# A change to a kernel

A Trainium2 kernel in Tile for eight cores. Each change is traced through the code before it is run; then its result is given, and at the end why.

## The inputs

From the reference program:

~~~python
kernel_name = 'mk_seq_postln_d1_jaxref_r8_d3b959'
~~~

The reference program's inputs, by name, type and shape, before any split over the cores:

~~~text
L0_attn_x: bfloat16 [16, 512, 128]
L0_attn_wq: bfloat16 [128, 1024]
L0_attn_wk_down: bfloat16 [128, 64]
L0_attn_wv_down: bfloat16 [128, 64]
L0_attn_wk_up: bfloat16 [32, 128]
L0_attn_wv_up: bfloat16 [32, 128]
L0_attn_wo: bfloat16 [1024, 128]
L0_ffn_w1_w: bfloat16 [512, 128]
L0_ffn_w1_s: bfloat16 [512]
L0_ffn_w2_w: bfloat16 [512, 128]
L0_ffn_w2_s: bfloat16 [512]
L0_ffn_h1_w: bfloat16 [512, 512]
L0_ffn_h1_s: bfloat16 [512]
L0_ffn_h2_w: bfloat16 [512, 512]
L0_ffn_h2_s: bfloat16 [512]
L0_ffn_w3_w: bfloat16 [128, 512]
L0_ffn_w3_s: bfloat16 [128]
~~~

## The kernel

This version passes the check below.

~~~python
import concourse.bass as bass
import concourse.tile as tile
from concourse import mybir
from concourse.libnrt import (
    PhysicalAddress,
    get_dma_mask_from_physical,
    logical_to_physical_core_id,
)
from concourse.masks import make_identity
BF = mybir.dt.bfloat16
F32 = mybir.dt.float32
ACT = mybir.ActivationFunctionType
ALU = mybir.AluOpType
ET = mybir.EngineType
X = mybir.AxisListType.X
def input_shard_spec():
    return {"L0_attn_x": (("core_a", "core_b", "hbm"), None, None)}
def kernel(tc, ins, outs):
    nc = tc.nc
    out = outs[0]
    x = ins["L0_attn_x"]
    B, T, D, H, G, L = 2, 512, 128, 8, 2, 32
    SC = 128 ** -0.5
    from contextlib import ExitStack
    with ExitStack() as es:
        cp = es.enter_context(tc.tile_pool(name="const", bufs=1))
        wk = es.enter_context(tc.tile_pool(name="work", bufs=2))
        big = es.enter_context(tc.tile_pool(name="big", bufs=2, space=bass.MemoryType.PSUM))
        sm = es.enter_context(tc.tile_pool(name="sm", bufs=4, space=bass.MemoryType.PSUM))
        def ct(shape, dt, name):
            return cp.tile(shape, dt, name=name)
        x_nat = [ct([128, 4, 128], BF, f"xn{b}") for b in range(B)]
        wq = [ct([128, 512], BF, f"wq{g}") for g in range(G)]
        wku = ct([32, 128], BF, "wku")
        wvu = ct([32, 128], BF, "wvu")
        wkd = ct([128, 64], BF, "wkd")
        wvd = ct([128, 64], BF, "wvd")
        wo = ct([128, 8, 128], BF, "wo")
        w1 = ct([128, 4, 128], BF, "w1")
        w2 = ct([128, 4, 128], BF, "w2")
        h1 = ct([128, 4, 512], BF, "h1")
        h2 = ct([128, 4, 512], BF, "h2")
        w3 = ct([128, 512], BF, "w3")
        sc_bf = ct([128, 17], BF, "scbf")
        sy, sa = nc.sync, nc.scalar
        sy.dma_start(out=x_nat[0][:], in_=x[0].rearrange("(p t) d -> p t d", t=4))
        sa.dma_start(out=wkd[:], in_=ins["L0_attn_wk_down"][:, :])
        sy.dma_start(out=wq[0][:], in_=ins["L0_attn_wq"][:, 0:512])
        sa.dma_start(out=wku[:], in_=ins["L0_attn_wk_up"][:, :])
        sy.dma_start(out=wvd[:], in_=ins["L0_attn_wv_down"][:, :])
        sy.dma_start(out=wq[1][:], in_=ins["L0_attn_wq"][:, 512:1024])
        sy.dma_start(out=x_nat[1][:], in_=x[1].rearrange("(p t) d -> p t d", t=4))
        sy.dma_start(out=wvu[:], in_=ins["L0_attn_wv_up"][:, :])
        sy.dma_start(out=w1[:], in_=ins["L0_ffn_w1_w"].rearrange("(p t) i -> p t i", t=4))
        sy.dma_start(out=w2[:], in_=ins["L0_ffn_w2_w"].rearrange("(p t) i -> p t i", t=4))
        sy.dma_start(out=h1[:], in_=ins["L0_ffn_h1_w"].rearrange("(p t) i -> p t i", t=4))
        for k, nm in enumerate(["w1_s", "w2_s", "h1_s", "h2_s"]):
            sy.dma_start(out=sc_bf[:, 4 * k:4 * k + 4], in_=ins["L0_ffn_" + nm].rearrange("(p t) -> p t", t=4))
        sy.dma_start(out=sc_bf[:, 16:17], in_=ins["L0_ffn_w3_s"].rearrange("(p t) -> p t", t=1))
        sy.dma_start(out=wo[:], in_=ins["L0_attn_wo"].rearrange("(h e) m -> e h m", h=8))
        sy.dma_start(out=h2[:], in_=ins["L0_ffn_h2_w"].rearrange("(p t) i -> p t i", t=4))
        sy.dma_start(out=w3[:], in_=ins["L0_ffn_w3_w"][:, :])
        warm = ct([128, 512], BF, "warm")
        nc.vector.memset(warm[:], 0.0)
        ident = ct([128, 128], BF, "ident")
        make_identity(nc, ident[:])
        wps = sm.tile([128, 512], F32, name="wps", tag="sm")
        def keep_warm(n, w=128):
            for _ in range(n):
                nc.tensor.matmul(wps[:, 0:w], lhsT=warm[:, 0:128], rhs=warm[:, 0:w], start=True, stop=True)
        V = ct([128, B, 4, G, 33], BF, "V")
        nc.gpsimd.memset(V[:, :, :, :, 32:33], 1.0)
        nhalf = ct([128, 4], F32, "nhalf")
        nc.gpsimd.memset(nhalf[:], -0.5)
        s_f = ct([128, 17], F32, "sf")
        def evac(eng, dst, src):
            if eng == "a":
                nc.scalar.copy(dst, src)
            else:
                nc.vector.tensor_copy(dst, src)
        def transpose4(dst, srcs, np_=128, eng="v"):
            ps = sm.tile([128, 4, 128], BF, name="tp", tag="sm")
            for k, s in enumerate(srcs):
                nc.tensor.transpose(ps[:, k, 0:np_], s, ident[0:np_, 0:np_])
            evac(eng, dst, ps[:, 0:len(srcs), 0:np_])
        xT = [ct([128, 512], BF, f"xT{b}") for b in range(B)]
        def do_xT(b, engs="vv"):
            xv = xT[b][:].rearrange("d (p t) -> d t p", t=4)
            pss = [sm.tile([128, 2, 128], BF, name="tpx", tag="sm") for _ in range(2)]
            for t in range(4):
                nc.tensor.transpose(pss[t // 2][:, t % 2, :], x_nat[b][:, t, :], ident[:])
            for hf in range(2):
                evac(engs[hf], xv[:, 2 * hf:2 * hf + 2, :], pss[hf][:])
        wkdT = ct([32, G, 128], BF, "wkdT")
        Wk = ct([128, G, 128], BF, "Wk")
        def do_wkdT():
            ps = sm.tile([32, G, 128], BF, name="pswk", tag="sm")
            for g in range(G):
                nc.tensor.transpose(ps[:, g, :], wkd[:, 32 * g:32 * g + 32], ident[:])
            nc.vector.tensor_copy(wkdT[:], ps[:])
        def do_Wk(eng="v"):
            ps = sm.tile([128, G, 128], F32, name="psW", tag="sm")
            for g in range(G):
                nc.tensor.matmul(ps[:, g, :], lhsT=wkdT[:, g, :], rhs=wku[:], start=True, stop=True)
            evac(eng, Wk[:], ps[:])
        qT = [[ct([128, 4, 512], BF, "qT00")]]
        kT = [[ct([128, 512], BF, "kT00")]]
        def do_k(b, g, eng="v"):
            ps = sm.tile([128, 512], F32, name="psk", tag="sm")
            nc.tensor.matmul(ps[:], lhsT=Wk[:, g, :], rhs=xT[b][:], start=True, stop=True)
            evac(eng, kT[b][g][:], ps[:])
        def do_q(b, g, h, eng="v"):
            ps = sm.tile([128, 512], F32, name="psq", tag="sm")
            nc.tensor.matmul(ps[:], lhsT=wq[g][:, 128 * h:128 * h + 128], rhs=xT[b][:], start=True, stop=True)
            evac(eng, qT[b][g][:, h, :], ps[:])
        wqT = ct([128, 8, 128], BF, "wqT")
        wkuT = ct([128, 1, 32], BF, "wkuT")
        A = [ct([128, 128], BF, f"A{g}") for g in range(G)]
        wkr = ct([128, G, 4, 32], BF, "wkr")
        qa = {(b, g): ct([128, 512], BF, f"qa{b}{g}") for b, g in [(0, 1), (1, 0), (1, 1)]}
        kr = {k: ct([128, 512], BF, f"kr{k[0]}{k[1]}") for k in qa}
        def do_wqT(g, eng="v"):
            transpose4(wqT[:, 4 * g:4 * g + 4, :], [wq[g][:, 128 * k:128 * k + 128] for k in range(4)], eng=eng)
        def do_A(g, eng="v"):
            ps = sm.tile([128, 128], F32, name="psA", tag="sm")
            for h in range(4):
                nc.tensor.matmul(ps[:, 32 * h:32 * h + 32], lhsT=wqT[:, 4 * g + h, :], rhs=wkuT[:, 0, :], start=True, stop=True)
            evac(eng, A[g][:], ps[:])
        def do_kr(b, g, eng="v"):
            ps = sm.tile([128, 512], F32, name="psk", tag="sm")
            nc.tensor.matmul(ps[:], lhsT=wkr[:, g, :, :].rearrange("d c l -> d (c l)"), rhs=xT[b][:], start=True, stop=True)
            evac(eng, kr[b, g][:], ps[:])
        def do_qa(b, g, eng="v"):
            ps = sm.tile([128, 512], F32, name="psq", tag="sm")
            nc.tensor.matmul(ps[:], lhsT=A[g][:], rhs=xT[b][:], start=True, stop=True)
            evac(eng, qa[b, g][:], ps[:])
        def do_v(b):
            ps = sm.tile([128, 4, G, 32], F32, name="psv", tag="sm")
            for j in range(4):
                nc.tensor.matmul(ps[:, j, :, :].rearrange("p g l -> p (g l)"), lhsT=xT[b][:, 128 * j:128 * j + 128], rhs=wvd[:], start=True, stop=True)
            nc.vector.tensor_copy(V[:, b, :, :, 0:32], ps[:])
        ynT = [[ct([128, 512], BF, f"ynT{b}{g}") for g in range(G)] for b in range(B)]
        halves = [(b, g, hp) for b in range(B) for g in range(G) for hp in range(2)]
        WID = [512, 384, 384]
        P = {}
        def score(k, jj):
            b, g, hp = halves[k]
            if hp == 0:
                P[b, g, jj] = wk.tile([128, 4, WID[jj]], BF, name=f"P{jj}")
            pt = P[b, g, jj]
            ps = big.tile([128, 2, 512], F32, name="ps", tag="big")
            for j, o in ([(jj, 0)] if jj < 2 else [(2, 0), (3, 256)]):
                for c in range(2):
                    h = 2 * hp + c
                    if (b, g) == (0, 0):
                        lhsT, rhs = kT[b][g][:, 128 * j:128 * j + 128], qT[b][g][:, h, 128 * j:512]
                    else:
                        rows = slice(32 * h, 32 * h + 32)
                        lhsT, rhs = kr[b, g][rows, 128 * j:128 * j + 128], qa[b, g][rows, 128 * j:512]
                    nc.tensor.matmul(ps[:, c, o:o + 512 - 128 * j], lhsT=lhsT, rhs=rhs, start=True, stop=True)
            nc.scalar.activation(pt[:, 2 * hp:2 * hp + 2, :], ps[:, :, 0:WID[jj]], ACT.Exp, scale=SC)
            if jj < 2:
                v = pt[:, 2 * hp:2 * hp + 2, 0:128]
                pat = [[0, 2], [1, 128]]
                nc.gpsimd.affine_select(out=v, in_=v, pattern=pat, compare_op=ALU.is_ge, fill=0.0, base=0, channel_multiplier=-1)
            else:
                for o in (0, 256):
                    v = pt[:, 2 * hp:2 * hp + 2, o:o + 128]
                    nc.gpsimd.affine_select(out=v, in_=v, pattern=[[0, 2], [1, 128]], compare_op=ALU.is_ge, fill=0.0, base=0, channel_multiplier=-1)
        YN = {}
        YP = {}
        ND = {(k, r): 2 if k < 4 else 4 for k in range(7) for r in ((0, 1, 2), (3,))}
        def pv_mm(k, rows):
            b, g, hp = halves[k]
            if k not in YP:
                yb = sm.tile([128, 512], F32, name="yp", tag="sm")
                YP[k] = yb[:, 0:264].rearrange("p (i c l) -> p i c l", i=4, c=2), yb
            yp, yb = YP[k]
            for _ in range(ND.get((k, rows), 0)):
                nc.tensor.matmul(yb[:, 384:512], lhsT=warm[:, 0:128], rhs=warm[:, 0:128], start=True, stop=True)
            for i in rows:
                for c in range(2):
                    for j in range(i + 1):
                        jj = min(j, 2)
                        o = 128 * (i - j) + (256 if j == 3 else 0)
                        nc.tensor.matmul(yp[:, i, c, :], lhsT=P[b, g, jj][:, 2 * hp + c, o:o + 128],
                                         rhs=V[:, b, j, g, :], start=(j == 0), stop=(j == i))
        def pv_norm(k):
            b, g, hp = halves[k]
            if hp == 0:
                YN[b, g] = wk.tile([128, 4, 4, 32], BF, name="yn")
            yp = YP[k][0]
            rs = wk.tile([128, 4, 2, 1], F32, name="rs")
            nc.vector.reciprocal(rs[:], yp[:, :, :, 32:33])
            nc.vector.tensor_tensor(YN[b, g][:, :, 2 * hp:2 * hp + 2, :], yp[:, :, :, 0:32], rs[:].broadcast_to([128, 4, 2, 32]), ALU.mult)
        def pva(k):
            pv_mm(k, (0, 1, 2))
        def pvb(k):
            pv_mm(k, (3,))
            pv_norm(k)
        def pv(k):
            pva(k)
            pvb(k)
        def yT(b, g):
            tp = sm.tile([128, 4, 128], BF, name="tpy", tag="sm")
            for i in range(4):
                nc.tensor.transpose(tp[:, i, :], YN[b, g][:, i, :, :].rearrange("p h l -> p (h l)"), ident[:])
            nc.vector.tensor_copy(ynT[b][g][:], tp[:].rearrange("p i q -> p (i q)"))
        Bm = ct([128, G, 128], BF, "Bm")
        wvuT = ct([128, 1, 32], BF, "wvuT")
        def do_Bm0():
            transpose4(wvuT[:], [wvu[:]], 32)
        def do_Bm1():
            ps = sm.tile([128, G, 128], F32, name="psB", tag="sm")
            for g in range(G):
                for h in range(4):
                    nc.tensor.matmul(ps[32 * h:32 * h + 32, g, :], lhsT=wvuT[:, 0, :], rhs=wo[:, 4 * g + h, :], start=True, stop=True)
            nc.vector.tensor_copy(Bm[:], ps[:])
        def ln_stats(ps, n, how):
            st = wk.tile([128, 4, 6], F32, name="st")
            mv = wk.tile([128, 4, 2], F32, name="mv")
            rstd = wk.tile([128, 4], F32, name="rstd")
            ve = wk.tile([128, 4], F32, name="ve")
            for t in range(n):
                nc.vector.bn_stats(st[:, t, :], ps[:, t, :])
            for t in range(n):
                nc.vector.bn_aggr(mv[:, t, :], st[:, t, :])
            nc.vector.tensor_scalar(ve[:, 0:n], mv[:, 0:n, 1], 1e-5, None, ALU.add)
            if how == "pool":
                nc.gpsimd.tensor_tensor(rstd[:, 0:n], ve[:, 0:n], nhalf[:, 0:n], ALU.pow)
            else:
                nc.scalar.activation(rstd[:, 0:n], ve[:, 0:n], ACT.Sqrt)
                nc.vector.reciprocal(rstd[:, 0:n], rstd[:, 0:n])
            return ps, n, mv, rstd
        def ln_apply(dst, st):
            ps, n, mv, rstd = st
            for t in range(n):
                nc.vector.tensor_scalar(dst[:, t, :], ps[:, t, :], mv[:, t, 0:1], rstd[:, t:t + 1], ALU.subtract, ALU.mult)
        LN = {}
        z = [ct([128, 4, 128], BF, f"z{b}") for b in range(B)]
        zT = [ct([128, 4, 128], BF, f"zT{b}") for b in range(B)]
        PSO = {}
        def wo_mm(b, ts):
            if b not in PSO:
                PSO[b] = sm.tile([128, 4, 128], F32, name="pso", tag="sm")
            for t in ts:
                nc.tensor.matmul(PSO[b][:, t, :], lhsT=xT[b][:].rearrange("c (p t) -> c t p", t=4)[:, t, :], rhs=ident[:], start=True, stop=False)
                for g in range(G):
                    nc.tensor.matmul(PSO[b][:, t, :], lhsT=ynT[b][g][:].rearrange("c (p t) -> c t p", t=4)[:, t, :], rhs=Bm[:, g, :],
                                     start=False, stop=(g == 1))
        def wo_ln(b):
            LN[b] = ln_stats(PSO[b], 4, "pool")
        def do_zT(b, eng="v"):
            transpose4(zT[b][:], [z[b][:, t, :] for t in range(4)], eng=eng)
        w1T = ct([128, 4, 128], BF, "w1T")
        w2T = ct([128, 4, 128], BF, "w2T")
        h1T = ct([128, 4, 4, 128], BF, "h1T")
        h2T = ct([128, 4, 4, 128], BF, "h2T")
        w3T = ct([128, 4, 128], BF, "w3T")
        w3s = ct([128, 512], BF, "w3s")
        def do_scales():
            nc.gpsimd.tensor_copy(s_f[:], sc_bf[:])
            nc.gpsimd.tensor_scalar(w3s[:], w3[:], s_f[:, 16:17], None, ALU.mult)
        def do_w12(i, eng="v"):
            d, s = [(w1T, w1), (w2T, w2)][i]
            transpose4(d[:], [s[:, t, :] for t in range(4)], eng=eng)
        def do_h(hT, hn, ob, eng="v"):
            v = hn[:, ob, :].rearrange("o (p t) -> o t p", t=4)
            transpose4(hT[:, :, ob, :], [v[:, t, :] for t in range(4)], eng=eng)
        def do_w3(eng="v"):
            v = w3s[:].rearrange("o (p t) -> o t p", t=4)
            transpose4(w3T[:], [v[:, t, :] for t in range(4)], eng=eng)
        hA = [ct([128, 4, 512], BF, f"hA{b}") for b in range(B)]
        hB = [ct([128, 4, 512], BF, f"hB{b}") for b in range(B)]
        hC = [ct([128, 4, 512], BF, f"hC{b}") for b in range(B)]
        L0 = {}
        def ffn0_mm(b, t, pool):
            zz = zT[b][:].rearrange("d t p -> d (t p)")
            if pool is big:
                ps = big.tile([128, 2, 512], F32, name="pab", tag="big")
                pa, pb = ps[:, 0, :], ps[:, 1, :]
            else:
                pa = sm.tile([128, 512], F32, name="pa", tag="sm")[:]
                pb = sm.tile([128, 512], F32, name="pb", tag="sm")[:]
            nc.tensor.matmul(pa, lhsT=w1T[:, t, :], rhs=zz, start=True, stop=True)
            nc.tensor.matmul(pb, lhsT=w2T[:, t, :], rhs=zz, start=True, stop=True)
            g1 = wk.tile([128, 512], BF, name="g1")
            nc.scalar.activation(g1[:], pa, ACT.Silu, scale=s_f[:, t:t + 1])
            L0[b, t] = pb, g1
        def ffn0_gate(b, t):
            pb, g1 = L0[b, t]
            nc.vector.scalar_tensor_tensor(hA[b][:, t, :], pb, s_f[:, 4 + t:5 + t], g1[:], ALU.mult, ALU.mult)
        HP = {}
        def ffn_mm(b, src, hT, op):
            ps = HP[b, op] = big.tile([128, 2, 512], F32, name="psh", tag="big")
            for c in range(2):
                for t in range(4):
                    nc.tensor.matmul(ps[:, c, :], lhsT=hT[:, t, 2 * op + c, :], rhs=src[:, t, :], start=(t == 0), stop=(t == 3))
        def ffn_act(b, dst, so, op):
            for c in range(2):
                ob = 2 * op + c
                nc.scalar.activation(dst[:, ob, :], HP[b, op][:, c, :], ACT.Gelu, scale=s_f[:, so + ob:so + ob + 1])
        def ffn_s(b, src, dst, hT, so, c0, c1, obs):
            for ob in obs:
                ps = sm.tile([128, c1 - c0], F32, name="pss", tag="sm")
                for t in range(4):
                    nc.tensor.matmul(ps[:], lhsT=hT[:, t, ob, :], rhs=src[:, t, c0:c1], start=(t == 0), stop=(t == 3))
                nc.scalar.activation(dst[:, ob, c0:c1], ps[:], ACT.Gelu, scale=s_f[:, so + ob:so + ob + 1])
        def ffn_h(b, src, dst, hT, so, c0=0, c1=512, ops=(0, 1)):
            for op in ops:
                ps = big.tile([128, 2, 512], F32, name="psh", tag="big")
                for c in range(2):
                    ob = 2 * op + c
                    for t in range(4):
                        nc.tensor.matmul(ps[:, c, 0:c1 - c0], lhsT=hT[:, t, ob, :], rhs=src[:, t, c0:c1], start=(t == 0), stop=(t == 3))
                for c in range(2):
                    ob = 2 * op + c
                    nc.scalar.activation(dst[:, ob, c0:c1], ps[:, c, 0:c1 - c0], ACT.Gelu, scale=s_f[:, so + ob:so + ob + 1])
        ob_ = [ct([128, 4, 128], BF, f"o{b}") for b in range(B)]
        PS3 = {}
        def ffn3(b, t0, t1):
            ps = PS3[b, t0] = sm.tile([128, t1 - t0, 128], F32, name="ps3", tag="sm")
            for t in range(t0, t1):
                nc.tensor.matmul(ps[:, t - t0, :], lhsT=zT[b][:, t, :], rhs=ident[:], start=True, stop=False)
                for kb in range(4):
                    nc.tensor.matmul(ps[:, t - t0, :], lhsT=hC[b][:, kb, 128 * t:128 * t + 128], rhs=w3T[:, kb, :], start=False, stop=(kb == 3))
        def ln3(b, t0, t1, how):
            LN[b, t0] = ln_stats(PS3[b, t0], t1 - t0, how)
        recv = ct([128, B, 8, 512], BF, "recv")
        ov = out.rearrange("(r b) (p t) d -> b p r (t d)", b=B, t=4)
        chunks = [(0, 0, 512), (1, 0, 256), (1, 256, 512)]
        def gather(cc, cs):
            for arm in tc.SwitchCoreId([ET.Pool, ET.SP]):
                rank = arm.logical % 8
                base = arm.logical - rank
                par = arm.node_id_4 & 1
                if rank == 0:
                    n = 0
                    for r in range(1, 8):
                        n += bin(get_dma_mask_from_physical(
                            logical_to_physical_core_id(base + r, par, trn_type="TRN2"), arm.pa.phys)).count("1")
                    if cs[0] == 0:
                        cc.wait_entry_barrier(synchronizes=[recv[:]])
                    for c in cs:
                        b, f0, f1 = chunks[c]
                        nc.sync.dma_start(out=ov[b, :, 0, f0:f1], in_=ob_[b][:].rearrange("p t d -> p (t d)")[:, f0:f1])
                        cc.wait_inc(cc.sems[c], n, acquire=[recv[:, b, :, f0:f1]])
                        nc.sync.dma_start(out=ov[b, :, 1:8, f0:f1], in_=recv[:, b, 1:8, f0:f1])
                else:
                    tgt = PhysicalAddress.from_phys(logical_to_physical_core_id(base, par, trn_type="TRN2"))
                    mask = get_dma_mask_from_physical(arm.pa.phys, tgt.phys)
                    for c in cs:
                        b, f0, f1 = chunks[c]
                        cc.remote_dma(recv[:, b, rank, f0:f1], ob_[b][:].rearrange("p t d -> p (t d)")[:, f0:f1], remote_sem=cc.sems[c],
                                      pid=tgt.pnc, routing_id=tgt.rid, dma_engine_mask=mask)
        with tc.collective(replica_groups=[list(range(8))], shared_outs=[recv[:]], sems=len(chunks)) as cc, \
                tc.manual_schedule(engines={ET.PE, ET.Activation, ET.DVE, ET.Pool}):
            keep_warm(4, 512)
            do_xT(0, "av")
            do_wkdT()
            keep_warm(2)
            do_q(0, 0, 0, "v")
            do_Wk("a")
            do_q(0, 0, 1, "v")
            do_k(0, 0, "a")
            keep_warm(4)
            nc.gpsimd.tensor_copy(wkr[:], wkd[:].rearrange("d (g o l) -> d g o l", g=2, o=1).broadcast_to([128, 2, 4, 32]))
            F = {
                0: lambda: (do_q(0, 0, 2), do_q(0, 0, 3, "a")),
                1: lambda: (transpose4(wkuT[:], [wku[:]], 32), do_wqT(1)),
                2: lambda: (do_A(1), do_kr(0, 1)),
                3: lambda: (do_v(0), do_qa(0, 1)),
                4: lambda: pva(0),
                5: lambda: pvb(0),
                6: lambda: (do_xT(1), do_wqT(0)),
                7: lambda: pva(1),
                8: lambda: (pvb(1), do_A(0)),
                9: lambda: (do_kr(1, 0), yT(0, 0)),
                10: lambda: (do_qa(1, 0), do_v(1)),
                11: lambda: (pva(2), do_scales()),
                12: lambda: (pvb(2), do_w12(0), do_Bm0()),
                13: lambda: pva(3),
                14: lambda: pvb(3),
                15: lambda: (do_kr(1, 1), do_qa(1, 1)),
                16: lambda: (yT(0, 1), do_Bm1()),
                17: lambda: wo_mm(0, (0, 1)),
                18: lambda: (wo_mm(0, (2, 3)), wo_ln(0)),
                19: lambda: do_w12(1),
                20: lambda: pva(4),
                21: lambda: (pvb(4), ln_apply(z[0], LN[0])),
                22: lambda: pva(5),
                23: lambda: (pvb(5), do_zT(0)),
            }
            for k in range(8):
                for jj in range(3):
                    score(k, jj)
                    F[3 * k + jj]()
            ffn0_mm(0, 0, big)
            pv_mm(6, (0, 1, 2))
            pv_mm(6, (3,))
            ffn0_mm(0, 1, big)
            pv_mm(7, (0, 1, 2, 3))
            ffn0_gate(0, 0)
            pv_norm(6)
            ffn0_gate(0, 1)
            do_h(h1T, h1, 0, "a")
            ffn0_mm(0, 2, big)
            yT(1, 0)
            pv_norm(7)
            ffn0_mm(0, 3, big)
            do_h(h1T, h1, 1, "a")
            ffn0_gate(0, 2)
            yT(1, 1)
            do_h(h1T, h1, 2, "a")
            ffn0_gate(0, 3)
            wo_mm(1, (0, 1, 2, 3))
            do_h(h1T, h1, 3)
            wo_ln(1)
            ffn_mm(0, hA[0], h1T, 0)
            ffn_act(0, hB[0], 8, 0)
            do_h(h2T, h2, 0)
            do_h(h2T, h2, 1)
            ln_apply(z[1], LN[1])
            ffn_mm(0, hA[0], h1T, 1)
            ffn_act(0, hB[0], 8, 1)
            do_h(h2T, h2, 2)
            do_h(h2T, h2, 3)
            do_zT(1)
            do_w3("a")
            ffn0_mm(1, 0, sm)
            ffn0_mm(1, 1, sm)
            ffn0_gate(1, 0)
            ffn0_gate(1, 1)
            ffn_mm(0, hB[0], h2T, 0)
            ffn0_mm(1, 2, sm)
            ffn0_mm(1, 3, sm)
            ffn0_gate(1, 2)
            ffn0_gate(1, 3)
            ffn_mm(0, hB[0], h2T, 1)
            ffn_act(0, hC[0], 12, 0)
            ffn_act(0, hC[0], 12, 1)
            ffn_s(1, hA[1], hB[1], h1T, 8, 0, 256, (0, 1, 2, 3))
            ffn3(0, 0, 4)
            ln3(0, 0, 4, "pool")
            ffn_s(1, hA[1], hB[1], h1T, 8, 256, 512, (0, 1, 2, 3))
            ln_apply(ob_[0], LN[0, 0])
            gather(cc, [0])
            ffn_s(1, hB[1], hC[1], h2T, 12, 0, 256, (0, 1, 2, 3))
            ffn_s(1, hB[1], hC[1], h2T, 12, 256, 512, (0, 1))
            ffn3(1, 0, 2)
            ln3(1, 0, 2, "pool")
            ffn_s(1, hB[1], hC[1], h2T, 12, 256, 512, (2, 3))
            ln_apply(ob_[1][:, 0:2, :], LN[1, 0])
            ffn3(1, 2, 4)
            ln3(1, 2, 4, "act")
            ln_apply(ob_[1][:, 2:4, :], LN[1, 2])
            gather(cc, [1, 2])
~~~

## The check

Each version is built for the chip and then run in the instruction-level simulator with its race detector on. The run must end, and the outputs must be finite and agree with the reference within bounds. A version can fail by a data race, a semaphore race, a deadlock, NaN or inf, wrong values, a read of memory that it has not written, or a refusal by the build. The simulator fills memory that was never written with NaN and refuses most reads of bytes that still belong to an earlier tile. Tile gives a tile its slot at its first write; tiles of one tag take their slots in the order in which the code first writes them, while other ready work may be reordered; a deadlock over slots is found when the kernel is built.

## Change 1, to the kernel above

~~~diff
--- before.py
+++ after.py
@@ -30,7 +30,8 @@
         def ct(shape, dt, name):
             return cp.tile(shape, dt, name=name)
         x_nat = [ct([128, 4, 128], BF, f"xn{b}") for b in range(B)]
-        wq = [ct([128, 512], BF, f"wq{g}") for g in range(G)]
+        wq_all = ct([128, 1024], BF, "wq")
+        wq = [wq_all[:, 0:512], wq_all[:, 512:1024]]
         wku = ct([32, 128], BF, "wku")
         wvu = ct([32, 128], BF, "wvu")
         wkd = ct([128, 64], BF, "wkd")
@@ -45,10 +46,10 @@
         sy, sa = nc.sync, nc.scalar
         sy.dma_start(out=x_nat[0][:], in_=x[0].rearrange("(p t) d -> p t d", t=4))
         sa.dma_start(out=wkd[:], in_=ins["L0_attn_wk_down"][:, :])
-        sy.dma_start(out=wq[0][:], in_=ins["L0_attn_wq"][:, 0:512])
+        sy.dma_start(out=wq[0], in_=ins["L0_attn_wq"][:, 0:512])
         sa.dma_start(out=wku[:], in_=ins["L0_attn_wk_up"][:, :])
         sy.dma_start(out=wvd[:], in_=ins["L0_attn_wv_down"][:, :])
-        sy.dma_start(out=wq[1][:], in_=ins["L0_attn_wq"][:, 512:1024])
+        sy.dma_start(out=wq[1], in_=ins["L0_attn_wq"][:, 512:1024])
         sy.dma_start(out=x_nat[1][:], in_=x[1].rearrange("(p t) d -> p t d", t=4))
         sy.dma_start(out=wvu[:], in_=ins["L0_attn_wv_up"][:, :])
         sy.dma_start(out=w1[:], in_=ins["L0_ffn_w1_w"].rearrange("(p t) i -> p t i", t=4))
@@ -83,9 +84,10 @@
             for k, s in enumerate(srcs):
                 nc.tensor.transpose(ps[:, k, 0:np_], s, ident[0:np_, 0:np_])
             evac(eng, dst, ps[:, 0:len(srcs), 0:np_])
-        xT = [ct([128, 512], BF, f"xT{b}") for b in range(B)]
+        xT_all = ct([128, B, 512], BF, "xT")
+        xT = [xT_all[:, b, :] for b in range(B)]
         def do_xT(b, engs="vv"):
-            xv = xT[b][:].rearrange("d (p t) -> d t p", t=4)
+            xv = xT[b].rearrange("d (p t) -> d t p", t=4)
             pss = [sm.tile([128, 2, 128], BF, name="tpx", tag="sm") for _ in range(2)]
             for t in range(4):
                 nc.tensor.transpose(pss[t // 2][:, t % 2, :], x_nat[b][:, t, :], ident[:])
@@ -107,11 +109,11 @@
         kT = [[ct([128, 512], BF, "kT00")]]
         def do_k(b, g, eng="v"):
             ps = sm.tile([128, 512], F32, name="psk", tag="sm")
-            nc.tensor.matmul(ps[:], lhsT=Wk[:, g, :], rhs=xT[b][:], start=True, stop=True)
+            nc.tensor.matmul(ps[:], lhsT=Wk[:, g, :], rhs=xT[b], start=True, stop=True)
             evac(eng, kT[b][g][:], ps[:])
         def do_q(b, g, h, eng="v"):
             ps = sm.tile([128, 512], F32, name="psq", tag="sm")
-            nc.tensor.matmul(ps[:], lhsT=wq[g][:, 128 * h:128 * h + 128], rhs=xT[b][:], start=True, stop=True)
+            nc.tensor.matmul(ps[:], lhsT=wq[g][:, 128 * h:128 * h + 128], rhs=xT[b], start=True, stop=True)
             evac(eng, qT[b][g][:, h, :], ps[:])
         wqT = ct([128, 8, 128], BF, "wqT")
         wkuT = ct([128, 1, 32], BF, "wkuT")
@@ -128,11 +130,11 @@
             evac(eng, A[g][:], ps[:])
         def do_kr(b, g, eng="v"):
             ps = sm.tile([128, 512], F32, name="psk", tag="sm")
-            nc.tensor.matmul(ps[:], lhsT=wkr[:, g, :, :].rearrange("d c l -> d (c l)"), rhs=xT[b][:], start=True, stop=True)
+            nc.tensor.matmul(ps[:], lhsT=wkr[:, g, :, :].rearrange("d c l -> d (c l)"), rhs=xT[b], start=True, stop=True)
             evac(eng, kr[b, g][:], ps[:])
         def do_qa(b, g, eng="v"):
             ps = sm.tile([128, 512], F32, name="psq", tag="sm")
-            nc.tensor.matmul(ps[:], lhsT=A[g][:], rhs=xT[b][:], start=True, stop=True)
+            nc.tensor.matmul(ps[:], lhsT=A[g][:], rhs=xT[b], start=True, stop=True)
             evac(eng, qa[b, g][:], ps[:])
         def do_v(b):
             ps = sm.tile([128, 4, G, 32], F32, name="psv", tag="sm")
@@ -169,6 +171,7 @@
                     nc.gpsimd.affine_select(out=v, in_=v, pattern=[[0, 2], [1, 128]], compare_op=ALU.is_ge, fill=0.0, base=0, channel_multiplier=-1)
         YN = {}
         YP = {}
+        RS = ct([128, 64], F32, "RS")
         ND = {(k, r): 2 if k < 4 else 4 for k in range(7) for r in ((0, 1, 2), (3,))}
         def pv_mm(k, rows):
             b, g, hp = halves[k]
@@ -190,9 +193,9 @@
             if hp == 0:
                 YN[b, g] = wk.tile([128, 4, 4, 32], BF, name="yn")
             yp = YP[k][0]
-            rs = wk.tile([128, 4, 2, 1], F32, name="rs")
-            nc.vector.reciprocal(rs[:], yp[:, :, :, 32:33])
-            nc.vector.tensor_tensor(YN[b, g][:, :, 2 * hp:2 * hp + 2, :], yp[:, :, :, 0:32], rs[:].broadcast_to([128, 4, 2, 32]), ALU.mult)
+            rs = RS[:, 8 * k:8 * k + 8].rearrange("p (i c o) -> p i c o", i=4, o=1)
+            nc.vector.reciprocal(rs, yp[:, :, :, 32:33])
+            nc.vector.tensor_tensor(YN[b, g][:, :, 2 * hp:2 * hp + 2, :], yp[:, :, :, 0:32], rs.broadcast_to([128, 4, 2, 32]), ALU.mult)
         def pva(k):
             pv_mm(k, (0, 1, 2))
         def pvb(k):
@@ -216,11 +219,12 @@
                 for h in range(4):
                     nc.tensor.matmul(ps[32 * h:32 * h + 32, g, :], lhsT=wvuT[:, 0, :], rhs=wo[:, 4 * g + h, :], start=True, stop=True)
             nc.vector.tensor_copy(Bm[:], ps[:])
-        def ln_stats(ps, n, how):
+        def ln_stats(ps, n, how, into=None):
             st = wk.tile([128, 4, 6], F32, name="st")
-            mv = wk.tile([128, 4, 2], F32, name="mv")
-            rstd = wk.tile([128, 4], F32, name="rstd")
             ve = wk.tile([128, 4], F32, name="ve")
+            if into is None:
+                into = wk.tile([128, 4, 2], F32, name="mv"), wk.tile([128, 4], F32, name="rstd")
+            mv, rstd = into
             for t in range(n):
                 nc.vector.bn_stats(st[:, t, :], ps[:, t, :])
             for t in range(n):
@@ -244,12 +248,12 @@
             if b not in PSO:
                 PSO[b] = sm.tile([128, 4, 128], F32, name="pso", tag="sm")
             for t in ts:
-                nc.tensor.matmul(PSO[b][:, t, :], lhsT=xT[b][:].rearrange("c (p t) -> c t p", t=4)[:, t, :], rhs=ident[:], start=True, stop=False)
+                nc.tensor.matmul(PSO[b][:, t, :], lhsT=xT[b].rearrange("c (p t) -> c t p", t=4)[:, t, :], rhs=ident[:], start=True, stop=False)
                 for g in range(G):
                     nc.tensor.matmul(PSO[b][:, t, :], lhsT=ynT[b][g][:].rearrange("c (p t) -> c t p", t=4)[:, t, :], rhs=Bm[:, g, :],
                                      start=False, stop=(g == 1))
-        def wo_ln(b):
-            LN[b] = ln_stats(PSO[b], 4, "pool")
+        def wo_ln(b, into=None):
+            LN[b] = ln_stats(PSO[b], 4, "pool", into)
         def do_zT(b, eng="v"):
             transpose4(zT[b][:], [z[b][:, t, :] for t in range(4)], eng=eng)
         w1T = ct([128, 4, 128], BF, "w1T")
@@ -274,9 +278,11 @@
         hB = [ct([128, 4, 512], BF, f"hB{b}") for b in range(B)]
         hC = [ct([128, 4, 512], BF, f"hC{b}") for b in range(B)]
         L0 = {}
-        def ffn0_mm(b, t, pool):
+        def ffn0_mm(b, t, pool, papb=None):
             zz = zT[b][:].rearrange("d t p -> d (t p)")
-            if pool is big:
+            if papb:
+                pa, pb = papb
+            elif pool is big:
                 ps = big.tile([128, 2, 512], F32, name="pab", tag="big")
                 pa, pb = ps[:, 0, :], ps[:, 1, :]
             else:
@@ -316,6 +322,73 @@
                 for c in range(2):
                     ob = 2 * op + c
                     nc.scalar.activation(dst[:, ob, c0:c1], ps[:, c, 0:c1 - c0], ACT.Gelu, scale=s_f[:, so + ob:so + ob + 1])
+        onec = ct([128, 1], BF, "onec")
+        nc.gpsimd.memset(onec[:], 1.0)
+        okt = ct([128, 64], BF, "okt")
+        nokt = ct([1, 1], F32, "nokt")
+        bad = ct([1, 1], mybir.dt.int32, "bad")
+        kS = ct([128, 512], BF, "kS")
+        yS = ct([128, 4, B * 256], BF, "yS")
+        def guard_elem():
+            t1 = wk.tile([128, 64], F32, name="t1")
+            nc.vector.tensor_scalar(t1[:], RS[:], 1e25, None, ALU.is_le)
+            nc.vector.scalar_tensor_tensor(okt[:], RS[:], 1e-30, t1[:], ALU.is_ge, ALU.mult)
+        def guard_count():
+            ps = sm.tile([1, 64], F32, name="psg", tag="sm")
+            nc.tensor.matmul(ps[:], lhsT=onec[:], rhs=okt[:], start=True, stop=True)
+            nc.vector.reduce_sum(nokt[:], ps[:], axis=X)
+            nc.vector.tensor_scalar(bad[:], nokt[:], 8191.5, None, ALU.is_lt)
+        sS = ct([128, 512], F32, "sS")
+        pS = ct([128, 512], BF, "pS")
+        ptS = ct([128, 4, 128], BF, "ptS")
+        qS = ct([128, 512], BF, "qS")
+        mS = ct([128, 2], F32, "mS")
+        def slow_attention(f0, f1, tp):
+            with tc.For_i(0, B) as b, tc.For_i(0, G) as g:
+                xb = xT_all[:, bass.ds(b, 1), :].rearrange("d o q -> d (o q)")
+                nc.tensor.matmul(f0[:], lhsT=Wk[:, bass.ds(g, 1), :].rearrange("d o e -> d (o e)"), rhs=xb, start=True, stop=True)
+                nc.vector.tensor_copy(kS[:], f0[:])
+                with tc.For_i(0, 4) as h:
+                    nc.tensor.matmul(f0[:], lhsT=wq_all[:, bass.ds(g * 512 + h * 128, 128)], rhs=xb, start=True, stop=True)
+                    nc.vector.tensor_copy(qS[:], f0[:])
+                    for i in range(4):
+                        w = 128 * i + 128
+                        nc.tensor.matmul(f0[:, 0:w], lhsT=qS[:, w - 128:w], rhs=kS[:, 0:w], start=True, stop=True)
+                        nc.vector.tensor_scalar(sS[:, 0:w], f0[:, 0:w], SC, None, ALU.mult)
+                        nc.gpsimd.affine_select(out=sS[:, w - 128:w], in_=sS[:, w - 128:w], pattern=[[-1, 128]], compare_op=ALU.is_ge,
+                                                fill=-3e38, base=0, channel_multiplier=1)
+                        nc.vector.reduce_max(mS[:, 0:1], sS[:, 0:w], axis=X)
+                        nc.vector.tensor_scalar(sS[:, 0:w], sS[:, 0:w], mS[:, 0:1], None, ALU.subtract)
+                        nc.scalar.activation(pS[:, 0:w], sS[:, 0:w], ACT.Exp)
+                        for j in range(i + 1):
+                            nc.tensor.transpose(tp[:, j, :], pS[:, 128 * j:128 * j + 128], ident[:])
+                        nc.vector.tensor_copy(ptS[:, 0:i + 1, :], tp[:, 0:i + 1, :])
+                        for j in range(i + 1):
+                            nc.tensor.matmul(f1[:, 0:33], lhsT=ptS[:, j, :], rhs=V[:, bass.ds(b, 1), j, bass.ds(g, 1), :].rearrange("p o u l -> p (o u l)"),
+                                             start=(j == 0), stop=(j == i))
+                        nc.vector.reciprocal(mS[:, 1:2], f1[:, 32:33])
+                        nc.vector.tensor_scalar(yS[:, i, bass.ds(b * 256 + g * 128 + h * 32, 32)], f1[:, 0:32], mS[:, 1:2], None, ALU.mult)
+        def slow_path():
+            f0, f1 = [sm.tile([128, 512], F32, name=f"f{k}", tag="sm") for k in range(2)]
+            tp = sm.tile([128, 4, 128], BF, name="tpS", tag="sm")
+            slow_attention(f0, f1, tp)
+            for b in range(B):
+                for g in range(G):
+                    for i in range(4):
+                        nc.tensor.transpose(tp[:, i, :], yS[:, i, 256 * b + 128 * g:256 * b + 128 * g + 128], ident[:])
+                    nc.vector.tensor_copy(ynT[b][g][:], tp[:].rearrange("p i q -> p (i q)"))
+            PSO[0] = f1[:].rearrange("p (t m) -> p t m", t=4)
+            wo_mm(0, (0, 1, 2, 3))
+            wo_ln(0)
+            ln_apply(z[0], LN[0])
+            for t in range(4):
+                nc.tensor.transpose(tp[:, t, :], z[0][:, t, :], ident[:])
+            nc.vector.tensor_copy(zT[0][:], tp[:])
+            for t in range(4):
+                ffn0_mm(0, t, None, (f0[:], f1[:]))
+                ffn0_gate(0, t)
+            wo_mm(1, (0, 1, 2, 3))
+            wo_ln(1, LN[1][2:])
         ob_ = [ct([128, 4, 128], BF, f"o{b}") for b in range(B)]
         PS3 = {}
         def ffn3(b, t0, t1):
@@ -407,6 +480,7 @@
             ffn0_mm(0, 2, big)
             yT(1, 0)
             pv_norm(7)
+            guard_elem()
             ffn0_mm(0, 3, big)
             do_h(h1T, h1, 1, "a")
             ffn0_gate(0, 2)
@@ -414,8 +488,12 @@
             do_h(h1T, h1, 2, "a")
             ffn0_gate(0, 3)
             wo_mm(1, (0, 1, 2, 3))
+            guard_count()
             do_h(h1T, h1, 3)
             wo_ln(1)
+            flag = nc.values_load(bad[0:1, 0:1], engines=[ET.PE, ET.Activation, ET.DVE, ET.Pool, ET.SP], min_val=0, max_val=1)
+            with tc.If(flag > 0, preferred_fallthrough_block=False):
+                slow_path()
             ffn_mm(0, hA[0], h1T, 0)
             ffn_act(0, hB[0], 8, 0)
             do_h(h2T, h2, 0)
~~~

### Trace

1. The diff, in order.
 - `wq` becomes two slices of `wq_all` [128,1024]; both DMAs drop `[:]`.
 - `xT` becomes two slices of `xT_all` [128,2,512]; uses in `do_xT`, `do_k`, `do_q`, `do_kr`, `do_qa`, `wo_mm` drop `[:]`.
 - `pv_norm` writes its reciprocals into columns of a constant `RS` [128,64] F32.
 - `ln_stats` and `wo_ln` take an optional `into`; `ffn0_mm` takes an optional pair of PSUM views.
 - New constants: `onec`, `okt`, `nokt`, `bad`, `kS`, `yS`, `sS`, `pS`, `ptS`, `qS`, `mS`. New functions: `guard_elem`, `guard_count`, `slow_attention`, `slow_path`.
 - The schedule gains `guard_elem()`, `guard_count()`, `values_load` on five engines and a `tc.If` around `slow_path()`.

2. Views. `wq_all[:, 512:1024]` is `wq[1]`, loaded from the same DRAM columns 512:1024. `do_wqT(1)` slices `wq[g][:, 128*k:128*k+128]`, which for k=3 is columns 896..1023 of the whole. `do_v`, left as it was, uses `xT[b][:, 128*j:...]`, which also works on a view. Every use that wrote `xT[b][:]` appears in the diff. Do the merged tiles create a read of the other batch? `xT_all[:, 1, :]` is written by `do_xT(1)` in F[6]; its first readers are `do_kr(1,0)` and later steps. Batch 0 readers touch bytes 0..1023 only. Closed.

3. `RS`. For k=0 the columns are 0:8, for k=4 32:40, for k=7 56:64. The rearrange with i=4, o=1 gives c=2, matching `yp[:, :, :, 32:33]` of shape [128,4,2,1]. Calls to `pv_norm` run for k=0..5 through `pvb`, then 6, then 7, and `guard_elem()` follows `pv_norm(7)`. All 64 columns therefore have a writer before the whole-tile read, and Tile tracks that dependence even on the same engine, which matters because the Trainium skill says the vector engine's drain does not make a dependent small operand safe.

4. Guard arithmetic. Reciprocals within [1e-30, 1e25] give 1.0 in `t1` and in `okt`. The matmul has K=128, M=1, N=64: each column sums to 128 in fp32, and the row sum is 64*128 = 8192. `is_lt 8191.5` gives 0, so `bad` = 0 is written as int32. One missing entry gives 8191 and `bad` = 1; a NaN fails its comparisons and also counts as bad. Both values lie within `min_val=0, max_val=1`. Ones are exact in bf16. The output is [1,64] F32 in PSUM, read by the vector engine with one PSUM input; `nokt` and `bad` are in SBUF. `onec` is set by a gpsimd memset into SBUF before the matmul. Operands are legal.

5. Slots of tag `sm` (four). Around the guard the order of first writes is `pso` of b=1, `psg`, then the `tp` of `do_h(h1T, h1, 3)`. Could `psg` wait on a reader behind it? Earlier tiles `yp` 6 and 7, the `tp` of blocks 0..2 and both `tpy` have readers on the vector or scalar engine issued before `reduce_sum`. None of those readers depends on `psg`. `psg` is drained by `reduce_sum`, and the `tp` by its vector copy ahead of the branch.

6. Slots within the branch. `PSO[1]` must stay live, since `ln_apply(z[1], LN[1])` after the If reads it. `f0`, `f1` and `tpS` take three more: 1 + 3 = 4, exactly the tag's count. Does the path allocate a fifth? `wo_mm(0, ...)` finds `PSO[0]` set to a view of `f1`; the zT transposes use `tp` directly instead of `transpose4`; `ffn0_mm` uses `(f0[:], f1[:])`; `wo_mm(1)` finds `PSO[1]` present. No fifth tile. `wps` was last used by the opening `keep_warm(4)`, so it holds nothing. The fit is exact and complete.

7. Slots of `work`, bufs=2. `mv` and `rstd`: LN[0] takes one, LN[1] a second. The branch's `wo_ln(0)` takes a third, on the slot of the first, whose last reader `ln_apply(z[0], LN[0])` was in F[21]. `wo_ln(1, LN[1][2:])` reuses `(mv, rstd)`: the tuple is (ps, n, mv, rstd), so `[2:]` is the right pair. `LN[0,0]` comes later, after its predecessor's readers. `st`, `ve` and `g1` are consumed immediately by instructions already issued.

8. Values after a branch not taken. Does any later line hold a Python name that only the branch writes? The branch replaces `PSO[0]`, `LN[0]` and `L0[0,t]`; later code uses `L0[1,t]`, `LN[1]`, `LN[0,0]`, `PS3`, none of them branch-only. `LN[1]` still names the outer `mv`, `rstd` and `PSO[1]`, written on both paths. `z[0]`, `zT[0]`, `hA[0]` and `ynT` hold their fast-path data. The consumers that would need new data, `ffn_mm(0, hA[0], ...)`, `ffn3(0, 0, 4)` and `ln_apply(z[1], ...)`, come after the If.

9. Slow path, first and last trips. b=g=h=0: `wq_all` columns 0..127; `yS` columns 0..31. b=g=1, h=3: `wq_all` columns 896..1023; `yS` 256+128+96 = 480..511, within 512. i=3: w=512, one bank; i=0: w=128. The mask keeps partition p >= column, causal for query-major scores. `ptS[:, j, :]` is written for j up to i before its reads. `f1[:, 0:33]` accumulates as one group, start at j=0 and stop at j=i. The `V` view of sizes 1,1,33 flattens to 33 contiguous elements. `affine_select` works on `sS` in SBUF, never PSUM. Nothing out of range.

10. PSUM rules in the branch. `wo_mm(0)` on `f1` opens and closes each t group before the next, so a later start clearing the bank's bits, as the Trainium skill describes, cannot spoil an open sum. `pa` and `pb` sit in two tiles, hence two banks. Tile orders the cross-engine accesses.

11. Control flow. `flag` is loaded by all four compute engines and SP after the write of `bad`. Each core decides alone, and the branch holds no remote DMA or `cc` wait, so peers' counts n are unchanged. How the builder handles nested loops in a manual schedule is not printed; no printed line conflicts with it. SBUF growth is about 11 KiB on a total well under the limit.

12. Weighing. No certain fault appears. The riskiest new access is the branch's fourth `sm` slot beside the live `PSO[1]`, closed by `PSO[0] = f1[:].rearrange(...)` and the passed `(f0[:], f1[:])`, which avoid a fifth tile. A remaining risk is the build's handling of the branch and loops. The forecast is a pass.

Verdict before the run: it passes the check (chance of passing: 77 in 100).

### Result

The version passed the check.

## Why change 1 passed

A near version deadlocked:

~~~text
concourse.bass_interp.DeadlockException: Deadlock detected!
Tile psk_905 (needed by I-881, BassTileLoopBlock from kernel.py::340) is waiting for a slot of tag 'sm' of pool 'sm' (bufs=4); only 1 of that tag's slots is held (by pso_830), but this control-flow block can't start until as many are free as its body uses.
If the tiles on a line above must be live at the same time, raise bufs= for their tag or give some of them another tag.
Core 0 deadlocked waiting for tile slot psk_905 (space=PSUM, bytes=262144, tag=Some("sm_sm_104")) in instruction I-881
[cut]
~~~

From that version to this one (the hunks that bear on the fault; one other is left out):

~~~diff
--- before.py
+++ after.py
@@ -245,6 +245,6 @@
         zT = [ct([128, 4, 128], BF, f"zT{b}") for b in range(B)]
         PSO = {}
-        def wo_mm(b, ts, fresh=False):
-            if b not in PSO or fresh:
+        def wo_mm(b, ts):
+            if b not in PSO:
                 PSO[b] = sm.tile([128, 4, 128], F32, name="pso", tag="sm")
             for t in ts:
@@ -279,7 +279,9 @@
         hC = [ct([128, 4, 512], BF, f"hC{b}") for b in range(B)]
         L0 = {}
-        def ffn0_mm(b, t, pool):
+        def ffn0_mm(b, t, pool, papb=None):
             zz = zT[b][:].rearrange("d t p -> d (t p)")
-            if pool is big:
+            if papb:
+                pa, pb = papb
+            elif pool is big:
                 ps = big.tile([128, 2, 512], F32, name="pab", tag="big")
                 pa, pb = ps[:, 0, :], ps[:, 1, :]
@@ -337,49 +339,52 @@
             nc.vector.reduce_sum(nokt[:], ps[:], axis=X)
             nc.vector.tensor_scalar(bad[:], nokt[:], 8191.5, None, ALU.is_lt)
-        def slow_attention():
+        sS = ct([128, 512], F32, "sS")
+        pS = ct([128, 512], BF, "pS")
+        ptS = ct([128, 4, 128], BF, "ptS")
+        qS = ct([128, 512], BF, "qS")
+        mS = ct([128, 2], F32, "mS")
+        def slow_attention(f0, f1, tp):
             with tc.For_i(0, B) as b, tc.For_i(0, G) as g:
                 xb = xT_all[:, bass.ds(b, 1), :].rearrange("d o q -> d (o q)")
-                ps = sm.tile([128, 512], F32, name="psk", tag="sm")
-                nc.tensor.matmul(ps[:], lhsT=Wk[:, bass.ds(g, 1), :].rearrange("d o e -> d (o e)"), rhs=xb, start=True, stop=True)
-                nc.vector.tensor_copy(kS[:], ps[:])
+                nc.tensor.matmul(f0[:], lhsT=Wk[:, bass.ds(g, 1), :].rearrange("d o e -> d (o e)"), rhs=xb, start=True, stop=True)
+                nc.vector.tensor_copy(kS[:], f0[:])
                 with tc.For_i(0, 4) as h:
-                    ps = sm.tile([128, 512], F32, name="psq", tag="sm")
-                    nc.tensor.matmul(ps[:], lhsT=wq_all[:, bass.ds(g * 512 + h * 128, 128)], rhs=xb, start=True, stop=True)
-                    qS = wk.tile([128, 512], BF, name="qS")
-                    nc.vector.tensor_copy(qS[:], ps[:])
+                    nc.tensor.matmul(f0[:], lhsT=wq_all[:, bass.ds(g * 512 + h * 128, 128)], rhs=xb, start=True, stop=True)
+                    nc.vector.tensor_copy(qS[:], f0[:])
                     for i in range(4):
                         w = 128 * i + 128
-                        ps = sm.tile([128, 512], F32, name="ss", tag="sm")
-                        nc.tensor.matmul(ps[:, 0:w], lhsT=qS[:, w - 128:w], rhs=kS[:, 0:w], start=True, stop=True)
-                        s = wk.tile([128, 512], F32, name="sS")
-                        nc.vector.tensor_scalar(s[:, 0:w], ps[:, 0:w], SC, None, ALU.mult)
-                        nc.gpsimd.affine_select(out=s[:, w - 128:w], in_=s[:, w - 128:w], pattern=[[-1, 128]], compare_op=ALU.is_ge,
+                        nc.tensor.matmul(f0[:, 0:w], lhsT=qS[:, w - 128:w], rhs=kS[:, 0:w], start=True, stop=True)
+                        nc.vector.tensor_scalar(sS[:, 0:w], f0[:, 0:w], SC, None, ALU.mult)
+                        nc.gpsimd.affine_select(out=sS[:, w - 128:w], in_=sS[:, w - 128:w], pattern=[[-1, 128]], compare_op=ALU.is_ge,
                                                 fill=-3e38, base=0, channel_multiplier=1)
-                        m = wk.tile([128, 1], F32, name="mS")
-                        nc.vector.reduce_max(m[:], s[:, 0:w], axis=X)
-                        nc.vector.tensor_scalar(s[:, 0:w], s[:, 0:w], m[:, 0:1], None, ALU.subtract)
-                        pr = wk.tile([128, 512], BF, name="pS")
-                        nc.scalar.activation(pr[:, 0:w], s[:, 0:w], ACT.Exp)
-                        pt = wk.tile([128, 4, 128], BF, name="ptS")
-                        transpose4(pt[:, 0:i + 1, :], [pr[:, 128 * j:128 * j + 128] for j in range(i + 1)])
-                        yp = sm.tile([128, 33], F32, name="ypS", tag="sm")
+                        nc.vector.reduce_max(mS[:, 0:1], sS[:, 0:w], axis=X)
+                        nc.vector.tensor_scalar(sS[:, 0:w], sS[:, 0:w], mS[:, 0:1], None, ALU.subtract)
+                        nc.scalar.activation(pS[:, 0:w], sS[:, 0:w], ACT.Exp)
                         for j in range(i + 1):
-                            nc.tensor.matmul(yp[:], lhsT=pt[:, j, :], rhs=V[:, bass.ds(b, 1), j, bass.ds(g, 1), :].rearrange("p o u l -> p (o u l)"),
+                            nc.tensor.transpose(tp[:, j, :], pS[:, 128 * j:128 * j + 128], ident[:])
+                        nc.vector.tensor_copy(ptS[:, 0:i + 1, :], tp[:, 0:i + 1, :])
+                        for j in range(i + 1):
+                            nc.tensor.matmul(f1[:, 0:33], lhsT=ptS[:, j, :], rhs=V[:, bass.ds(b, 1), j, bass.ds(g, 1), :].rearrange("p o u l -> p (o u l)"),
                                              start=(j == 0), stop=(j == i))
-                        r = wk.tile([128, 1], F32, name="rS")
-                        nc.vector.reciprocal(r[:], yp[:, 32:33])
-                        nc.vector.tensor_scalar(yS[:, i, bass.ds(b * 256 + g * 128 + h * 32, 32)], yp[:, 0:32], r[:, 0:1], None, ALU.mult)
+                        nc.vector.reciprocal(mS[:, 1:2], f1[:, 32:33])
+                        nc.vector.tensor_scalar(yS[:, i, bass.ds(b * 256 + g * 128 + h * 32, 32)], f1[:, 0:32], mS[:, 1:2], None, ALU.mult)
         def slow_path():
-            slow_attention()
+            f0, f1 = [sm.tile([128, 512], F32, name=f"f{k}", tag="sm") for k in range(2)]
+            tp = sm.tile([128, 4, 128], BF, name="tpS", tag="sm")
+            slow_attention(f0, f1, tp)
             for b in range(B):
                 for g in range(G):
-                    transpose4(ynT[b][g][:].rearrange("c (i q) -> c i q", i=4),
-                               [yS[:, i, 256 * b + 128 * g:256 * b + 128 * g + 128] for i in range(4)])
-            wo_mm(0, (0, 1, 2, 3), fresh=True)
+                    for i in range(4):
+                        nc.tensor.transpose(tp[:, i, :], yS[:, i, 256 * b + 128 * g:256 * b + 128 * g + 128], ident[:])
+                    nc.vector.tensor_copy(ynT[b][g][:], tp[:].rearrange("p i q -> p (i q)"))
+            PSO[0] = f1[:].rearrange("p (t m) -> p t m", t=4)
+            wo_mm(0, (0, 1, 2, 3))
             wo_ln(0)
             ln_apply(z[0], LN[0])
-            do_zT(0)
             for t in range(4):
-                ffn0_mm(0, t, sm)
+                nc.tensor.transpose(tp[:, t, :], z[0][:, t, :], ident[:])
+            nc.vector.tensor_copy(zT[0][:], tp[:])
+            for t in range(4):
+                ffn0_mm(0, t, None, (f0[:], f1[:]))
                 ffn0_gate(0, t)
             wo_mm(1, (0, 1, 2, 3))
~~~

The riskiest place is the branch's demand on tag `sm`, which has `bufs=4` while `PSO[1]` stays live for `ln_apply(z[1], LN[1])` after the `If`. The message states the rule: a control-flow block cannot start until as many slots are free as its body uses. In the near version each loop body made its own tiles: `psk`, then `psq`, `ss`, `ypS` and the `tp` of `transpose4`. Those first writes lie inside the loop block, so the block needed its slots free at its start. One slot was held by `pso_830`, so at most three were free, and the build stopped at `psk_905`.

Here `f0`, `f1` and `tp` are created in `slow_path` and handed over by `slow_attention(f0, f1, tp)`; no `sm.tile` stands in a `For_i`. Their first writes still lie inside the loop block, so it needs three slots. `PSO[0] = f1[:].rearrange(...)`, `papb` and the direct transposes into `tp` keep the rest of the branch to the same three. Three plus `pso` is four, which fits.

One hunk of the diff is not printed, and the near run shows nothing about it. The SBUF temporaries moved from `wk` to constants too, and the message does not name that pool.

On a chip. No chip run of this version is shown, and a pass in the simulator leaves that open.

The trace in hindsight. Step 6 decided it: three branch tiles beside `PSO[1]`, four in all. It counted live tiles and did not name the block rule, but its count also satisfies that rule.

Step 11 gives "about 11 KiB" without a count. Per partition, the new tiles take 4096 for `yS`, 2048 for `sS`, 1024 each for `kS`, `pS`, `ptS`, `qS`, and less than 1 KiB of small ones, so about 10.4 KiB by shape; with `t1` twice (512) it is about 11. Recounted, the figure holds.

Step 11 left the builder's handling of nested loops in a manual schedule open; the pass settles that it builds. Whether the check's inputs took the branch is not shown, so the slow path's values in steps 9 and 10 rest on the code alone.

To carry over. When a branch or loop is added to a Tile kernel and a tile of some tag that its body does not use is held across it, count the slots of that tag that its body takes at first writes, and add the tiles held across it: the sum must fit `bufs`, because the block needs those slots free before it starts.
